# Graph attention encoder-decoder block with a final adjacency propagation over 4096 nodes

A Trainium2 kernel in raw Bass, and a series of changes to it. Each change is traced through the code, then its result is given.

Eight passes, four for the encoder and four for the decoder, each treat one pair of heads and one chunk of 2048 columns, walking 32 tiles of 128 nodes through a ring of four SBUF slots. SP brings adjacency tiles (as fp32 in passes 0 and 2, where DVE converts them to 8-bit masks kept in `adj8`, and as masks in the other passes), ACT computes tanh and exp, DVE applies the mask, and the sums gather in the eight PSUM banks of `ps`. Tiles in `KEPT` are written to `e_d` as fp16 high and low parts in the encoder and reloaded in the decoder. After each encoder pass DVE evacuates `ps` and the denominators travel through DRAM to be inverted; batch norm and the encoder MLP come before the decoder passes, and the decoder MLP, layer norm and a PE loop over eight adjacency groups follow them. All engines run their own streams and are ordered only by counted semaphores.

## The inputs

The reference program's inputs, by name, type and shape:

~~~text
x: float32 [4096, 256]
adj: float32 [4096, 4096]
L0_gnn_W: float32 [4, 64, 64]
L0_gnn_V: float32 [4, 2, 64, 1]
L0_gnn_enc_bn_gamma: float32 [256]
L0_gnn_enc_bn_beta: float32 [256]
L0_gnn_enc_mlp_W: float32 [256, 256]
L0_gnn_enc_mlp_b: float32 [256]
L0_gnn_enc_mlp_bn_gamma: float32 [256]
L0_gnn_enc_mlp_bn_beta: float32 [256]
L0_gnn_dec_mlp_W: float32 [256, 256]
L0_gnn_dec_mlp_b: float32 [256]
L0_gnn_dec_mlp_bn_gamma: float32 [256]
L0_gnn_dec_mlp_bn_beta: float32 [256]
~~~

## The kernel

This version passes the check below. Parts that the changes do not touch are left out, as marked.

~~~python
from contextlib import ExitStack
import concourse.bass as bass
from concourse import mybir
ALU = mybir.AluOpType
ACT = mybir.ActivationFunctionType
F32 = mybir.dt.float32
F16 = mybir.dt.float16
F8 = mybir.dt.float8e4
ds = bass.ds
P = 128
N = 4096
F = 256
H = 4
D = F // H
NT = N // P
NB = F // P
HP = 2
CH = 2048
NCH = N // CH
BK = 512
NC = N // BK
PASSES = NCH * NB
RING = 4
CYCLE = 8
ITS = NT // CYCLE
EPS_BN = 1e-6
EPS_LN = 1e-5
EPS_NORM = 1e-12
TINY = 1e-30
SCALE = 2048.0
KEPT = [1, 5]
SPLIT = [3, 7]
MADE = [u for u in range(CYCLE) if u not in KEPT]
ALL = list(range(CYCLE))
GI = 512
NG = N // GI
GT = GI // P
def build(nc, xT, x, adjT, W, WT, V, enc_g, enc_b, encm_WT, encm_bias, encm_g, encm_b,
          decm_WT, decm_bias, decm_g, decm_b, out):
    adj8 = nc.dram_tensor("adj8", [N, N // 4], F32, kind="Internal").ap()
    f1_d = nc.dram_tensor("f1_d", [H, N], F32, kind="Internal").ap()
    e_d = nc.dram_tensor("e_d", [PASSES * ITS * len(KEPT) * P, 2 * HP * CH], F16, kind="Internal").ap()
    den_d = nc.dram_tensor("den_d", [H, N], F32, kind="Internal").ap()
    rec_d = nc.dram_tensor("rec_d", [H, N], F32, kind="Internal").ap()
    with ExitStack() as ctx:
        def sb(name, shape, dt=F32):
            return ctx.enter_context(nc.sbuf_tensor(name, shape, dt))
        def sem(name):
            return ctx.enter_context(nc.semaphore(name))
# ... lines 50 to 76 left out
        ps = ctx.enter_context(nc.psum_tensor("ps", [P, 8, BK], F32))
# ... lines 78 to 114 left out
        def first_visit(p):
            return p in (0, NB)
        def visit(p):
            return sum(first_visit(q) for q in range(p))
        def reload(p):
            return p - visit(p)
        def chunk(p):
            return (p % PASSES) // NB
        def pair(p):
            return p % NB
        def tile_of(it, u):
            return it * CYCLE + u
        def first_it(it):
            return isinstance(it, int) and it == 0
        def very_first(p, it, u):
            return p == 0 and first_it(it) and u < RING
        def computed(p):
            return ALL if p < PASSES else MADE
        def in_slot(p, u):
            return [v for v in computed(p) if v % RING == u % RING]
        def made(p, it, u):
            if p < PASSES:
                return NT * p + tile_of(it, u) + 1
            return NT * PASSES + len(MADE) * (ITS * (p - PASSES) + it) + MADE.index(u) + 1
        def kept(p, it, u):
            return len(KEPT) * (ITS * (p % PASSES) + it) + KEPT.index(u) + 1
        def splits(p, it, u):
            return len(SPLIT) * (ITS * (p - PASSES) + it) + SPLIT.index(u) + 1
        def loads(p, it, u):
            if p < PASSES:
                return reload(p) * NT // RING + it * CYCLE // RING + u // RING + 1
            us = in_slot(p, u)
            return reload(PASSES) * NT // RING + len(us) * (ITS * (p - PASSES) + it) + us.index(u) + 1
        def loaded(p, it, u):
            us = [v for v in KEPT if v % RING == u % RING]
            return len(us) * (ITS * (p - PASSES) + it) + us.index(u) + 1
        def before(p, it, u, us=None):
            mine = us(p, u) if us else [u % RING, u % RING + RING]
            if mine.index(u):
                return p, it, mine[mine.index(u) - 1]
            if first_it(it):
                return p - 1, ITS - 1, (us(p - 1, u) if us else mine)[-1]
            return p, it - 1, mine[-1]
        def halves(tiles, h=HP - 1):
            return HP * (tiles - 1) + h + 1
        def hi_lo(p):
            if p < PASSES - 1:
                return agg[:, 0, CH:N].bitcast(F16), agg[:, 1, CH:N].bitcast(F16)
            return stage[:, 0, :].bitcast(F16), stage[:, 1, :].bitcast(F16)
        def evacuations(p):
            return 4 * (p + 1) if p < PASSES else 4 * PASSES + 2 * (p + 1 - PASSES)
        def held(eng):
            eng.sem_inc(s["held"], 1)
        block = ctx.enter_context(nc.Block())
        @block.sync
        def _(sp):
# ... lines 171 to 182 left out
                    sp.dma_start(cols[:, :, k], v.rearrange("(b p) -> p b", p=P)).then_inc(s["cols_in"], 16)
            sp.dma_start(wenc[:, :, :], encm_WT.rearrange("(b p) o -> p b o", p=P)).then_inc(s["mlp_in"], 16)
            sp.dma_start(wdec[:, :, :], decm_WT.rearrange("(b p) o -> p b o", p=P)).then_inc(s["mlp_in"], 16)
            def store_f1(c):
                sp.wait_ge(s["f1_copied"], (c + 1) * NC // NCH)
                sp.dma_start(f1_d[:, c * CH:(c + 1) * CH], f1row[:, c * CH:(c + 1) * CH])\
                    .then_inc(s["f1_stored"], 16)
                sp.wait_ge(s["f1_stored"], 16 * (c + 1))
            def load_f1(p):
                for h in range(HP):
                    src = f1_d[pair(p) * HP + h:pair(p) * HP + h + 1, chunk(p) * CH:(chunk(p) + 1) * CH]
                    sp.dma_start(f1b[:, p % 2, h, :], src.to_broadcast([P, CH])).then_inc(f1_in[p % 2], 16)
            def next_f1(p):
                if 1 <= p and p + 1 < 2 * PASSES:
                    sp.wait_ge(s["tanh_done"], halves(made(p - 1, ITS - 1, CYCLE - 1)))
                    load_f1(p + 1)
            store_f1(0)
            load_f1(0)
            load_f1(1)
            def load_adj(p, it, u):
                sp.dma_start(stage[:, u % 2, :], adjT[ds(tile_of(it, u) * P, P), chunk(p) * CH:(chunk(p) + 1) * CH])\
                    .then_inc(stage_in[u % 2], 16)
            def bring_adj(p, it, us=ALL):
                if first_it(it) and us[0] == 0:
                    load_adj(p, 0, 0)
                    load_adj(p, 0, 1)
                    if p == 0:
                        store_f1(1)
                for u in us:
                    n = tile_of(it, u)
                    sp.wait_ge(s["mask_conv"], visit(p) * NT + n + 1)
                    if not (isinstance(it, int) and it == ITS - 1 and u + 2 >= CYCLE):
                        load_adj(p, it, u + 2)
                    sp.dma_start(adj8[ds(n * P, P), chunk(p) * CH // 4:(chunk(p) + 1) * CH // 4],
                                 mask_w[:, u % RING, :]).then_inc(adj_stored[u % RING], 16)
                    if u - 1 in KEPT:
                        store_e(p, it, u - 1)
            def load_masks(p, it, us=ALL):
                for u in us:
                    n = tile_of(it, u)
                    if u in computed(p):
                        if first_visit(p - 1) and first_it(it) and u < RING:
                            sp.wait_ge(adj_stored[u], 16 * visit(p) * NT // RING)
                        sp.wait_ge(s["p_ready"], halves(made(*before(p, it, u, in_slot))))
                        sp.dma_start(mask_w[:, u % RING, :], adj8[ds(n * P, P), chunk(p) * CH // 4:(chunk(p) + 1) * CH // 4])\
                            .then_inc(mask_in[u % RING], 16)
                    else:
                        load_e(p, it, u)
                    if p < PASSES:
                        if u - RING in KEPT:
                            store_e(p, it, u - RING)
                        if u == CYCLE - 1:
                            for v in KEPT:
                                if v >= RING:
                                    store_e(p, it, v)
            def store_e(p, it, u):
                k = kept(p, it, u)
                for a, (made_it, stored) in enumerate((("hi_split", "hi_stored"), ("lo_split", "lo_stored"))):
                    sp.wait_ge(s[made_it], k)
                    sp.dma_start(e_d[ds((k - 1) * P, P), a * HP * CH:(a + 1) * HP * CH], hi_lo(p)[a])\
                        .then_inc(s[stored], 16)
            def load_e(p, it, u):
                sp.wait_ge(s["e_used"], halves(NT * p + tile_of(it, u) - RING + 1))
                sp.dma_start(ering16[:, u % RING, :], e_d[ds((kept(p, it, u) - 1) * P, P), :])\
                    .then_inc(e_loaded[u % RING], 16)
            def spread_den(p):
                sp.wait_ge(s["evacuated"], evacuations(p))
                for h in range(HP):
                    sp.dma_start(den_d[pair(p) * HP + h:pair(p) * HP + h + 1, chunk(p) * CH:(chunk(p) + 1) * CH],
                                 rden[D * h:D * h + 1, :]).then_inc(s["den_stored"], 16)
                sp.wait_ge(s["den_stored"], 32 * (p + 1))
                for h in range(HP):
                    src = den_d[pair(p) * HP + h, chunk(p) * CH:(chunk(p) + 1) * CH]
                    sp.dma_start(dsm[D * h:D * h + D, :], src.rearrange("(q c) -> q c", c=32))\
                        .then_inc(s["den_in"], 16)
            def spread_rec(p):
                sp.wait_ge(s["rec_made"], 2 * (p + 1))
                for h in range(HP):
                    dst = rec_d[pair(p) * HP + h, chunk(p) * CH:(chunk(p) + 1) * CH]
                    sp.dma_start(dst.rearrange("(q c) -> q c", c=32), rsm[D * h:D * h + D, :])\
                        .then_inc(s["rec_stored"], 16)
                sp.wait_ge(s["rec_stored"], 32 * (p + 1))
                load_rec(p)
            def load_rec(p):
                for h in range(HP):
                    src = rec_d[pair(p) * HP + h:pair(p) * HP + h + 1, chunk(p) * CH:(chunk(p) + 1) * CH]
                    sp.dma_start(rden[D * h:D * h + D, :], src.to_broadcast([D, CH])).then_inc(s["rden_in"], 16)
            for p in range(2 * PASSES):
                tiles = bring_adj if first_visit(p) else load_masks
                if p == PASSES:
                    tiles(p, 0, [u for u in MADE if u < RING])
                    spread_den(p - 1)
                    spread_rec(p - 1)
                    for stored in ("hi_stored", "lo_stored"):
                        sp.wait_ge(s[stored], 16 * kept(p - 1, ITS - 1, KEPT[-1]))
                    tiles(p, 0, [u for u in KEPT if u < RING])
                    next_f1(p)
                    tiles(p, 0, ALL[RING:])
                else:
                    head = NB if first_visit(p) else RING
                    tiles(p, 0, ALL[:head])
                    if 1 <= p < PASSES:
                        spread_den(p - 1)
                    if p > PASSES:
                        sp.wait_ge(s["agg_done"], p - 1)
                        load_rec(p - 1)
                    next_f1(p)
                    tiles(p, 0, ALL[head:CYCLE - 2])
                    if 1 <= p < PASSES:
                        spread_rec(p - 1)
                    tiles(p, 0, ALL[CYCLE - 2:])
                with sp.Fori(1, ITS - 1) as it:
                    tiles(p, it)
                tiles(p, ITS - 1)
            sp.wait_ge(s["agg_done"], 2 * PASSES - 1)
            load_rec(2 * PASSES - 1)
            sp.wait_ge(s["e_used"], halves(2 * PASSES * NT))
            sp.dma_start(xn, x.rearrange("(t p) f -> p t f", p=P)).then_inc(s["xn_in"], 16)
            sp.wait_ge(s["agg_done"], 2 * PASSES)
            adj_v = adj8.rearrange("(t p) n -> p t n", p=P)
            def load_group(g, slot):
                sp.dma_start(adjg_w[:, slot, :, :], adj_v[:, :, ds(g * (GI // 4), GI // 4)]).then_inc(adjg_in[slot], 16)
            def store_group(g):
                for k in range(GT):
                    sp.wait_ge(s["y_ready"], GT * g + k + 1)
                    sp.dma_start(out[ds(g * GI + k * P, P), :], ybuf[:, k, :]).then_inc(out_free[k], 16)
            load_group(0, 0)
            load_group(1, 1)
            with sp.Fori(0, NG // 2 - 1) as gg:
                for v in range(2):
                    sp.wait_ge(s["u_full"], GT * (2 * gg + v + 1))
                    load_group(2 * gg + v + 2, v)
                    store_group(2 * gg + v)
            for g in range(NG - 2, NG):
                store_group(g)
            for k in range(GT):
                sp.wait_ge(out_free[k], 16 * NG + 16)
        @block.gpsimd
        def _(pool):
# ... lines 322 to 326 left out
            pool.affine_select(out=ident[:, :], in_=ident[:, :], compare_op=ALU.not_equal, fill=1.0,
                               base=0, pattern=[[-1, P]], channel_multiplier=1).then_inc(s["ident_set"], 1)
            pool.memset(vx[:, :, :, :], 1.0).then_inc(s["ones_set"], 1)
            pool.memset(ones16[:, :], 1.0).then_inc(s["ones_set"], 1)
            pool.memset(eps[:, 0:1], EPS_BN).then_inc(s["ones_set"], 1)
            pool.memset(eps[:, 1:2], EPS_LN).then_inc(s["ones_set"], 1)
            pool.wait_ge(s["ones_set"], 4)
            def steps(p, it):
                for u in ALL:
                    n = tile_of(it, u)
                    if not very_first(p, it, u):
                        pool.wait_ge(s["e_used"], halves(NT * p + n - RING + 1))
                    v = vals[:, ds(n, 1), pair(p) * P:(pair(p) + 1) * P].rearrange("p a c -> p (a c)")
                    w, w16 = vx[:, u % RING, :, :], vx16[:, u % RING, :]
# ... lines 341 to 361 left out
            for p in range(2 * PASSES):
                if p == 0:
                    pool.wait_ge(s["xw_free"], NT)
                if p == PASSES:
                    pool.wait_ge(s["e_used"], halves(NT * PASSES))
                    pool.memset(vx[:, :, :, :], 0.0).then_inc(s["vx_zero"], 1)
                    pool.wait_ge(s["vx_zero"], 1)
# ... lines 369 to 373 left out
        def _(act):
            def slot_free(p, it, u, h):
                if very_first(p, it, u):
                    if u < 2:
                        act.wait_ge(s["xw_free"], u + 1)
                    else:
                        act.wait_ge(s["xw_free"], NT)
                        act.wait_ge(s["f1_copied"], NC)
                    return
                q, jt, v = before(p, it, u)
                if q >= PASSES and v in SPLIT:
                    act.wait_ge(s["split_done"], halves(splits(q, jt, v), h))
                    return
                if q >= PASSES and v in KEPT:
                    h = HP - 1
                act.wait_ge(s["e_used"], halves(NT * q + tile_of(jt, v) + 1, h))
                if q < PASSES and v in KEPT:
                    act.wait_ge(s["lo_split"], kept(q, jt, v))
            def steps(p, it, us=ALL):
                for u in us:
                    if u in computed(p):
                        for h in range(HP):
                            k = pair(p) * HP + h
                            slot_free(p, it, u, h)
                            act.activation(ering[:, u % RING, h * CH:(h + 1) * CH], f1b[:, p % 2, h, :], ACT.Tanh,
                                           bias=f2h[:, ds(tile_of(it, u), 1), k], scale=0.5)\
                                .then_inc(s["tanh_done"], 1)
                        for h in range(HP):
                            e = ering[:, u % RING, h * CH:(h + 1) * CH]
                            act.wait_ge(s["tanh_done"], halves(made(p, it, u), h))
                            act.activation(e, e, ACT.Exp, scale=0.5).then_inc(s["e_ready"], 1)
            def elu_parts(k, v, full, free, room, bank, tmp, slot, bias):
                act.wait_ge(s[full], k + 1)
                if isinstance(k, int) and k == 0:
                    for stored in ("hi_stored", "lo_stored"):
                        act.wait_ge(s[stored], 16 * kept(PASSES - 1, ITS - 1, KEPT[-1]))
                if not (isinstance(k, int) and k < 4):
                    act.wait_ge(s[room], k - 3)
                b = cols[:, v % 2, bias:bias + 1] if bias is not None else 0.0
                act.activation(tmp[:, 0, slot + v, :], ps[:, bank + v, :], ACT.Exp, bias=b)
                act.activation(tmp[:, 1, slot + v, :], ps[:, bank + v, :], ACT.Relu, bias=b).then_inc(s[free], 1)
            def bn_sqrt(k):
                act.wait_ge(s["bn_mv"], k + 1)
                act.activation(bnc[:, k, :, 0], mv[:, :, 1], ACT.Sqrt, bias=eps[:, 0:1]).then_inc(s["bn_sd"], 1)
            def encoder():
                def piece(c, v):
                    for o in range(NB):
                        elu_parts(2 * c + o, 2 * v + o, "z_full", "z_free", "h_ready", 0, tmp_enc, 0, 2)
                for c in range(2):
                    piece(c, c)
                with act.Fori(1, NC // 2) as i:
                    for v in range(2):
                        piece(2 * i + v, v)
                bn_sqrt(1)
                with act.Fori(0, 2) as i:
                    for v in range(NC):
                        act.wait_ge(s["tr_full"], NC * i + v + 1)
                        act.activation(vals[:, ds(2 * (NC * i + v), 2), :].rearrange("p a f -> p (a f)"),
                                       ps[:, v, :], ACT.Copy).then_inc(s["tr_copied"], 1)
            def decoder():
                def y_piece(c, v):
                    for o in range(NB):
                        elu_parts(2 * c + o, 2 * v + o, "y_full", "y_free", "yc_ready", 4, tmp_dec, 4, None)
                def z_piece(c, v):
                    for o in range(NB):
                        elu_parts(2 * NC + 2 * c + o, 2 * v + o, "z_full", "z_free", "h_ready", 0, tmp_dec, 0, 5)
# ... lines 440 to 455 left out
            def ln_sqrt(g):
                act.wait_ge(s["ln_aggr"], 8 * (g + 1))
                act.activation(lnsd[:, 8 * g:8 * g + 8, 0], lnmv[:, 8 * g:8 * g + 8, 1], ACT.Sqrt,
                               bias=eps[:, 1:2]).then_inc(s["ln_sd"], 1)
            def hi(g):
                act.wait_ge(s["x1_done"], 8 * (g + 1))
                act.activation(x1s[:, 8 * g:8 * g + 8, 0:F], vals[:, 8 * g:8 * g + 8, :], ACT.Copy)\
                    .then_inc(s["hi_made"], 1)
            def lo(g):
                act.wait_ge(s["d_made"], g + 1)
                act.activation(x1s[:, 8 * g:8 * g + 8, F:2 * F], dtmp[:, 8 * (g % 2):8 * (g % 2) + 8, :],
                               ACT.Copy, scale=SCALE).then_inc(s["lo_made"], 1)
# ... lines 468 to 509 left out
        def _(dve):
# ... lines 511 to 531 left out
            def masks(p, it, us=ALL):
                for u in us:
                    if u not in computed(p):
                        continue
                    n = tile_of(it, u)
                    slot = u % RING
                    if first_visit(p):
                        dve.wait_ge(stage_in[u % 2], 16 * (visit(p) * NT // 2 + it * CYCLE // 2 + u // 2 + 1))
                        if not very_first(p, it, u):
                            dve.wait_ge(adj_stored[slot], 16 * (visit(p) * NT // RING + it * CYCLE // RING + u // RING))
                        held(dve)
                        dve.tensor_copy(mask[:, slot, :], stage[:, u % 2, :], saturate=False)\
                            .then_inc(s["mask_conv"], 1)
                        dve.wait_ge(s["mask_conv"], visit(p) * NT + n + 1)
                    else:
                        dve.wait_ge(mask_in[slot], 16 * loads(p, it, u))
                    for h in range(HP):
                        e = ering[:, slot, h * CH:(h + 1) * CH]
                        dve.wait_ge(s["e_ready"], halves(made(p, it, u), h))
                        held(dve)
                        if p < PASSES:
                            dve.tensor_tensor(e, e, mask[:, slot, :], ALU.mult).then_inc(s["p_ready"], 1)
                        else:
                            dve.scalar_tensor_tensor(out=e, in0=e, scalar=SCALE, in1=mask[:, slot, :],
                                                     op0=ALU.mult, op1=ALU.mult).then_inc(s["p_ready"], 1)
                    if p < PASSES and u in KEPT:
                        keep(p, it, u)
                    if p >= PASSES and u in SPLIT and not (p == PASSES and first_it(it) and u < RING):
                        split(p, it, u)
# ... lines 561 to 577 left out
            def split(p, it, u):
# ... lines 579 to 582 left out
                for h, (e, hi, lo) in enumerate(parts):
                    dve.wait_ge(s["p_ready"], halves(made(p, it, u), h))
                    if q >= PASSES:
                        dve.wait_ge(s["e_used"], halves(NT * q + tile_of(jt, v) + 1, h))
                    dve.tensor_copy(hi, e).then_inc(s["split_step"], 1)
                for h, (e, hi, lo) in enumerate(parts):
                    dve.wait_ge(s["split_step"], halves(k, h))
                    dve.tensor_tensor(lo, e, hi, ALU.subtract).then_inc(s["split_done"], 1)
            def evacuate(p):
                if p == PASSES - 2:
                    for stored in ("hi_stored", "lo_stored"):
                        dve.wait_ge(s[stored], 16 * kept(p, ITS - 1, KEPT[-1]))
                for h in range(HP):
                    dve.wait_ge(s["e_used"], halves(NT * (p + 1), h))
                    rows = slice(D * h, D * h + D)
                    a = agg[rows, pair(p), chunk(p) * CH:(chunk(p) + 1) * CH].rearrange("p (k n) -> p k n", k=4)
                    banks = slice(4 * h, 4 * h + 4)
                    if p < PASSES:
                        dve.tensor_copy(a, ps[0:D, banks, :]).then_inc(s["evacuated"], 1)
                        dve.tensor_copy(rden[D * h:D * h + 1, :].rearrange("p (k n) -> p k n", k=4),
                                        ps[D:D + 1, banks, :]).then_inc(s["evacuated"], 1)
                    else:
                        k = HP * (p - PASSES) + h + 1
                        dve.tensor_scalar(a, ps[D * (1 - h):D * (1 - h) + D, banks, :], 1.0 / SCALE, None, ALU.mult)\
                            .then_inc(s["u_step"], 1)
                        dve.wait_ge(s["u_step"], k)
                        dve.tensor_tensor(a, ps[rows, banks, :], a, ALU.add).then_inc(s["evacuated"], 1)
            def reciprocals(p):
                dve.wait_ge(s["den_in"], 32 * (p + 1))
                dve.tensor_scalar(dsm[:, :], dsm[:, :], TINY, None, ALU.max).then_inc(s["rec_made"], 1)
                dve.wait_ge(s["rec_made"], 2 * p + 1)
                dve.reciprocal(rsm[:, :], dsm[:, :]).then_inc(s["rec_made"], 1)
            def normalise(p):
                dve.wait_ge(s["rden_in"], 32 * (p + 1))
                dve.wait_ge(s["evacuated"], evacuations(p))
                a = agg[:, pair(p), chunk(p) * CH:(chunk(p) + 1) * CH]
                if p < PASSES:
                    dve.tensor_tensor(a, a, rden[:, :], ALU.mult).then_inc(s["agg_done"], 1)
                    dve.wait_ge(s["agg_done"], p + 1)
                    for k in range(4):
                        c = chunk(p) * 4 + k
                        last = dve.bn_stats(stats[:, pair(p), c, :], agg[:, pair(p), c * BK:(c + 1) * BK])
                    return last
                dve.scalar_tensor_tensor(out=a, in0=a, scalar=1.0 / SCALE, in1=rden[:, :], op0=ALU.mult,
                                         op1=ALU.mult).then_inc(s["agg_done"], 1)
            step = [0]
            def link(ins):
                step[0] += 1
                ins.then_inc(s["bn_step"], 1)
                dve.wait_ge(s["bn_step"], step[0])
            def bn_coefficients(k, gamma, beta):
                for b in range(NB):
                    last = dve.bn_aggr(mv[:, b, :], stats[:, b, :, :].rearrange("p c s -> p (c s)"))
                last.then_inc(s["bn_mv"], 1)
                dve.wait_ge(s["bn_mv"], k + 1)
                dve.wait_ge(s["bn_sd"], k + 1)
                c = bnc[:, k, :, :]
                link(dve.reciprocal(c[:, :, 1], c[:, :, 0]))
                link(dve.tensor_tensor(c[:, :, 1], c[:, :, 1], cols[:, :, gamma], ALU.mult))
                link(dve.tensor_tensor(c[:, :, 2], mv[:, :, 0], c[:, :, 1], ALU.mult))
                link(dve.tensor_tensor(c[:, :, 3], cols[:, :, beta], c[:, :, 2], ALU.subtract))
            def h_piece(base, c, v, tmp, src, dst):
                for o in range(NB):
                    k, slot = base + 2 * c + o, 2 * v + o
                    cc = ds(c * BK, BK)
                    e, r = tmp[:, 0, slot, :], tmp[:, 1, slot, :]
                    dve.wait_ge(s["z_free"], k + 1)
                    dve.scalar_tensor_tensor(out=r, in0=e, scalar=1.0, in1=r, op0=ALU.min, op1=ALU.add)\
                        .then_inc(s["elu_step"], 1)
                    dve.wait_ge(s["z_full"], base + 2 * c + 2)
                    dve.wait_ge(s["elu_step"], 2 * k + 1)
                    dve.scalar_tensor_tensor(out=dst[:, o, cc], in0=r, scalar=-1.0, in1=src[:, o, cc],
                                             op0=ALU.add, op1=ALU.add).then_inc(s["elu_step"], 1)
                    dve.wait_ge(s["elu_step"], 2 * k + 2)
                    dve.bn_stats(stats[:, o, ds(c, 1), :], dst[:, o, cc]).then_inc(s["h_ready"], 1)
            def yc_piece(c, v):
                for o in range(NB):
                    k, slot = 2 * c + o, 4 + 2 * v + o
                    e, r = tmp_dec[:, 0, slot, :], tmp_dec[:, 1, slot, :]
                    dve.wait_ge(s["y_free"], k + 1)
                    dve.scalar_tensor_tensor(out=r, in0=e, scalar=1.0, in1=r, op0=ALU.min, op1=ALU.add)\
                        .then_inc(s["y_step0"], 1)
                    dve.wait_ge(s["y_step0"], k + 1)
                    dve.tensor_scalar(yc[:, o, ds(c * BK, BK)], r, -1.0, None, ALU.add).then_inc(s["yc_ready"], 1)
            def encoder():
                bn_coefficients(0, 0, 1)
                for cc in (slice(0, BK), slice(BK, N)):
                    for b in range(NB):
                        dve.tensor_scalar(agg[:, b, cc], agg[:, b, cc], bnc[:, 0, b, 1:2], bnc[:, 0, b, 3:4],
                                          ALU.mult, ALU.add).then_inc(s["xn_ready"], 1)
                dve.wait_ge(s["xn_ready"], 2 * NB)
                with dve.Fori(0, NC // 2) as i:
                    for v in range(2):
                        h_piece(0, 2 * i + v, v, tmp_enc, agg, agg)
                dve.wait_ge(s["h_ready"], 2 * NC)
                bn_coefficients(1, 3, 4)
                for c in range(NC):
                    for b in range(NB):
                        a = agg[:, b, c * BK:(c + 1) * BK]
                        dve.tensor_scalar(a, a, bnc[:, 1, b, 1:2], bnc[:, 1, b, 3:4], ALU.mult, ALU.add)\
                            .then_inc(s["em_ready"], 1)
            for p in range(2 * PASSES):
# ... lines 685 to 689 left out
                    normalise(p - 1).then_inc(s["stats_done"], 1)
                    dve.wait_ge(s["stats_done"], 1)
                    dve.wait_ge(s["cols_in"], 16 * 8)
                    encoder()
                    for u in SPLIT:
                        if u < RING:
                            split(p, 0, u)
                else:
                    masks(p, 0, (0,))
                    if p:
                        evacuate(p - 1)
                    masks(p, 0, (1, 2, 3))
                masks(p, 0, (4,))
                if 1 <= p < PASSES:
                    reciprocals(p - 1)
                masks(p, 0, (5, 6, 7))
                masks(p, 1)
                if p >= 1 and p != PASSES:
                    normalise(p - 1)
                with dve.Fori(2, ITS) as it:
                    masks(p, it)
            evacuate(2 * PASSES - 1)
            normalise(2 * PASSES - 1)
            yc_piece(0, 0)
            with dve.Fori(0, NC // 2 - 1) as i:
                for v in range(2):
                    yc_piece(2 * i + v + 1, (v + 1) % 2)
                    h_piece(2 * NC, 2 * i + v, v, tmp_dec, yc, agg)
# ... lines 718 to 722 left out
            def sums(g):
                def tile_stats(j):
                    dve.wait_ge(s["sum_ready"], j + 1)
                    for t in range(2 * j, 2 * j + 2):
                        last = dve.bn_stats(lnst[:, t, :], vals[:, t, :])
                    return last
                for j in range(4 * g, 4 * g + 4):
                    dve.wait_ge(s["tr_full"], NT // 2 + j + 1)
                    dve.tensor_tensor(vals[:, 2 * j:2 * j + 2, :].rearrange("p a f -> p (a f)"), ps[:, j % 8, :],
                                      xn[:, 2 * j:2 * j + 2, :].rearrange("p a f -> p (a f)"), ALU.add)\
                        .then_inc(s["sum_ready"], 1)
                    if j > 4 * g:
                        tile_stats(j - 1)
                link(tile_stats(4 * g + 3))
                for t in range(8 * g, 8 * g + 8):
                    dve.bn_aggr(lnmv[:, t, :], lnst[:, t, :]).then_inc(s["ln_aggr"], 1)
            def norm(g):
                dve.wait_ge(s["ln_sd"], g + 1)
                t8 = slice(8 * g, 8 * g + 8)
                dve.reciprocal(lnsd[:, t8, 1], lnsd[:, t8, 0]).then_inc(s["ln_rec"], 1)
                dve.wait_ge(s["ln_rec"], g + 1)
                dve.wait_ge(s["ln_aggr"], 8 * (g + 1))
                for t in range(8 * g, 8 * g + 8):
                    dve.tensor_scalar(vals[:, t, :], vals[:, t, :], lnmv[:, t, 0:1], lnsd[:, t, 1:2],
                                      ALU.subtract, ALU.mult).then_inc(s["x1_done"], 1)
            def rest(g):
                t8 = slice(8 * g, 8 * g + 8)
                dve.wait_ge(s["hi_made"], g + 1)
                if g >= 2:
                    dve.wait_ge(s["lo_made"], g - 1)
                dve.tensor_tensor(dtmp[:, 8 * (g % 2):8 * (g % 2) + 8, :], vals[:, t8, :], x1s[:, t8, 0:F],
                                  ALU.subtract).then_inc(s["d_made"], 1)
            dve.wait_ge(s["xn_in"], 16)
            sums(0)
            sums(1)
            norm(0)
            sums(2)
            norm(1)
            rest(0)
            sums(3)
            norm(2)
            rest(1)
            norm(3)
            rest(2)
            rest(3)
            for k in range(GT):
                dve.memset(ybuf[:, k, 0:1], 0.0).then_inc(out_free[k], 16)
            dve.memset(degs[:, :, :], 0.0).then_inc(s["u_free"], GT)
            with dve.Fori(0, NG) as g:
                for k in range(GT):
                    r = GT * g + k
                    d = degs[:, k, :]
                    dve.wait_ge(s["lo_scaled"], r + 1)
                    dve.tensor_tensor(utmp[:, k, :], ps[:, k, 0:F], utmp[:, k, :], ALU.add)\
                        .then_inc(s["deg_step"], 1)
                    dve.wait_ge(s["deg_sqrt"], r + 1)
                    dve.tensor_copy(d[:, 1:2], ps[:, 4 + k, 0:1]).then_inc(s["u_free"], 1)
                    dve.tensor_scalar(d[:, 2:3], d[:, 0:1], EPS_NORM, None, ALU.max).then_inc(s["deg_step"], 1)
                    dve.wait_ge(s["deg_step"], 7 * r + 2)
                    dve.reciprocal(d[:, 3:4], d[:, 2:3]).then_inc(s["deg_step"], 1)
                    dve.wait_ge(s["deg_step"], 7 * r + 3)
                    dve.tensor_scalar(d[:, 4:5], d[:, 3:4], 1.0, None, ALU.add).then_inc(s["deg_step"], 1)
                    dve.wait_ge(s["deg_step"], 7 * r + 4)
                    dve.wait_ge(s["u_free"], GT + r + 1)
                    dve.tensor_tensor(d[:, 5:6], d[:, 4:5], d[:, 1:2], ALU.mult).then_inc(s["deg_step"], 1)
                    dve.wait_ge(s["deg_step"], 7 * r + 5)
# ... lines 789 to 792 left out
                    dve.scalar_tensor_tensor(out=utmp[:, k, :], in0=utmp[:, k, :], scalar=d[:, 6:7],
                                             in1=vals[:, ds(r, 1), :].rearrange("p a f -> p (a f)"),
                                             op0=ALU.mult, op1=ALU.add).then_inc(s["y_step"], 1)
                    dve.wait_ge(s["y_step"], 3 * r + 1)
                    dve.bn_stats(lnst[:, k, :], utmp[:, k, :]).then_inc(s["y_step"], 1)
# ... lines 798 to 800 left out
                    dve.wait_ge(s["y_sqrt"], r + 1)
                    dve.reciprocal(lnsd[:, k, 1:2], degs[:, k, 7:8]).then_inc(s["fin_step"], 1)
                    dve.wait_ge(s["fin_step"], r + 1)
                    dve.wait_ge(out_free[k], 16 * g + 16)
# ... lines 805 to 807 left out
        def _(pe):
            pe.wait_ge(s["w_in"], 16 * 4 * H)
            for b in range(NB):
                last = pe.matmul(ps[:, 0, b * 2 * H:(b + 1) * 2 * H], wtbd[:, b, :], vbd[:, b, :],
                                 start=True, stop=True)
            last.then_inc(s["wv_done"], 1)
            pe.wait_ge(s["wv_copied"], 1)
            def f1_rows(c):
# ... lines 816 to 819 left out
                for b in range(NB):
                    last = pe.matmul(ps[0:H, c % 4, :], wm[:, b, P:P + H], xTs[:, b, c * BK:(c + 1) * BK],
                                     start=(b == 0), stop=(b == NB - 1))
                last.then_inc(s["f1_full"], 1)
            for c in range(4):
                f1_rows(c)
# ... lines 826 to 870 left out
            def z_chunk(w, src, c, base):
                for o in range(NB):
                    k = base + 2 * c + o
                    if k >= 4:
                        pe.wait_ge(s["z_free"], k - 3)
                    for b in range(NB):
                        last = pe.matmul(ps[:, k % 4, :], w[:, b, o * P:(o + 1) * P],
                                         src[:, b, c * BK:(c + 1) * BK], start=(b == 0), stop=(b == NB - 1))
                    last.then_inc(s["z_full"], 1)
            def transposes(c, bank):
                for q in range(2):
                    for t in range(2):
                        for b in range(NB):
                            n = 4 * c + 2 * q + t
                            last = pe.transpose(ps[:, bank + q, t * F + b * P:t * F + (b + 1) * P],
                                                agg[:, b, n * P:(n + 1) * P], ident[:, :])
                    last.then_inc(s["tr_full"], 1)
            for p in range(2 * PASSES):
                if p == PASSES:
# ... lines 890 to 892 left out
                    for c in range(NC):
                        pe.wait_ge(s["xn_ready"], NB if c == 0 else 2 * NB)
                        z_chunk(wenc, agg, c, 0)
                    pe.wait_ge(s["z_free"], 2 * NC)
                    for c in range(NC):
                        pe.wait_ge(s["em_ready"], 2 * c + 2)
# ... lines 899 to 906 left out
            def y_chunk(c):
                pe.wait_ge(s["agg_done"], 2 * PASSES if c >= NC // NCH else 2 * PASSES - NB)
                for o in range(NB):
                    k = 2 * c + o
                    if k >= 4:
                        pe.wait_ge(s["y_free"], k - 3)
                    pe.matmul(ps[:, 4 + k % 4, :], wtbd[:, o, :], agg[:, o, c * BK:(c + 1) * BK],
                              start=True, stop=True).then_inc(s["y_full"], 1)
# ... lines 915 to 917 left out
            for c in range(NC):
                pe.wait_ge(s["yc_ready"], 2 * c + 2)
                z_chunk(wdec, yc, c, 2 * NC)
                if c + 2 < NC:
                    y_chunk(c + 2)
            pe.wait_ge(s["z_free"], 4 * NC)
            pe.wait_ge(s["y_free"], 2 * NC)
            for c in range(NC):
                pe.wait_ge(s["emb_ready"], 2 * c + 2)
                if c >= 4:
                    pe.wait_ge(s["sum_ready"], 2 * (c - 3))
                transposes(c, 2 * (c % 4))
            with pe.Fori(0, NG // 2) as gg:
                for v in range(2):
                    g = 2 * gg + v
                    pe.wait_ge(adjg_in[v], 16 * (gg + 1))
                    for k in range(GT):
                        pe.wait_ge(s["u_free"], GT * g + k + 1)
                        held(pe)
                        for t in range(NT):
                            if k == 0 and t % 8 == 0:
                                pe.wait_ge(s["lo_made"], t // 8 + 1)
                            w = adjg[:, v, t, k * P:(k + 1) * P]
                            pe.matmul(ps[:, 4 + k, 0:2], w, ones16[:, :], start=(t == 0), stop=(t == NT - 1))
                            last = pe.matmul(ps[:, k, :], w, x1s[:, t, :], start=(t == 0), stop=(t == NT - 1))
                        last.then_inc(s["u_full"], 1)
def kernel(x, adj, L0_gnn_W, L0_gnn_V, L0_gnn_enc_bn_gamma, L0_gnn_enc_bn_beta, L0_gnn_enc_mlp_W,
           L0_gnn_enc_mlp_b, L0_gnn_enc_mlp_bn_gamma, L0_gnn_enc_mlp_bn_beta, L0_gnn_dec_mlp_W,
           L0_gnn_dec_mlp_b, L0_gnn_dec_mlp_bn_gamma, L0_gnn_dec_mlp_bn_beta):
    import numpy as np
    import concourse.bacc as bacc
    from concourse.bass_utils import run_bass_kernel_spmd
    x, adj, W = np.asarray(x), np.asarray(adj), np.asarray(L0_gnn_W)
    host = {
        "xT": x.T, "x": x, "adjT": adj.T, "W": W, "WT": W.transpose(0, 2, 1), "V": L0_gnn_V,
        "enc_g": L0_gnn_enc_bn_gamma, "enc_b": L0_gnn_enc_bn_beta,
        "encm_WT": np.asarray(L0_gnn_enc_mlp_W).T, "encm_bias": L0_gnn_enc_mlp_b,
        "encm_g": L0_gnn_enc_mlp_bn_gamma, "encm_b": L0_gnn_enc_mlp_bn_beta,
        "decm_WT": np.asarray(L0_gnn_dec_mlp_W).T, "decm_bias": L0_gnn_dec_mlp_b,
        "decm_g": L0_gnn_dec_mlp_bn_gamma, "decm_b": L0_gnn_dec_mlp_bn_beta,
    }
    nc = bacc.Bacc("TRN2", target_bir_lowering=False, num_devices=1)
    arrays, args = {}, []
    for name, a in host.items():
        a = np.ascontiguousarray(a)
        arrays[f"in_{name}"] = a
        args.append(nc.dram_tensor(f"in_{name}", a.shape, mybir.dt.from_np(a.dtype), kind="ExternalInput").ap())
    out = nc.dram_tensor("out", [N, F], F32, kind="ExternalOutput").ap()
    build(nc, *args, out)
    r = run_bass_kernel_spmd(nc, [arrays], core_ids=[0])
    return r.results[0]["out"]
~~~

## The check

Each version is built for the chip and then run in the instruction-level simulator with its race detector on. The run must end, and the outputs must be finite and agree with the reference within bounds. A version can fail by a data race (a PSUM bank conflict among them), a semaphore race, a deadlock, NaN or inf, wrong values, a read of memory that it has not written, or a refusal by the build. The simulator fills memory that was never written with NaN and refuses most reads of bytes that still belong to an earlier tile.

## Change 1, to the kernel above

~~~diff
--- before.py
+++ after.py
@@ -642,28 +642,33 @@
                 link(dve.tensor_tensor(c[:, :, 2], mv[:, :, 0], c[:, :, 1], ALU.mult))
                 link(dve.tensor_tensor(c[:, :, 3], cols[:, :, beta], c[:, :, 2], ALU.subtract))
             def h_piece(base, c, v, tmp, src, dst):
+                k = base + 2 * c
+                cc = ds(c * BK, BK)
                 for o in range(NB):
-                    k, slot = base + 2 * c + o, 2 * v + o
-                    cc = ds(c * BK, BK)
-                    e, r = tmp[:, 0, slot, :], tmp[:, 1, slot, :]
-                    dve.wait_ge(s["z_free"], k + 1)
+                    e, r = tmp[:, 0, 2 * v + o, :], tmp[:, 1, 2 * v + o, :]
+                    dve.wait_ge(s["z_free"], k + o + 1)
                     dve.scalar_tensor_tensor(out=r, in0=e, scalar=1.0, in1=r, op0=ALU.min, op1=ALU.add)\
                         .then_inc(s["elu_step"], 1)
-                    dve.wait_ge(s["z_full"], base + 2 * c + 2)
-                    dve.wait_ge(s["elu_step"], 2 * k + 1)
-                    dve.scalar_tensor_tensor(out=dst[:, o, cc], in0=r, scalar=-1.0, in1=src[:, o, cc],
-                                             op0=ALU.add, op1=ALU.add).then_inc(s["elu_step"], 1)
-                    dve.wait_ge(s["elu_step"], 2 * k + 2)
+                dve.wait_ge(s["z_full"], k + 2)
+                for o in range(NB):
+                    dve.wait_ge(s["elu_step"], 2 * k + o + 1)
+                    dve.scalar_tensor_tensor(out=dst[:, o, cc], in0=tmp[:, 1, 2 * v + o, :], scalar=-1.0,
+                                             in1=src[:, o, cc], op0=ALU.add, op1=ALU.add)\
+                        .then_inc(s["elu_step"], 1)
+                for o in range(NB):
+                    dve.wait_ge(s["elu_step"], 2 * k + NB + o + 1)
                     dve.bn_stats(stats[:, o, ds(c, 1), :], dst[:, o, cc]).then_inc(s["h_ready"], 1)
             def yc_piece(c, v):
+                k = 2 * c
                 for o in range(NB):
-                    k, slot = 2 * c + o, 4 + 2 * v + o
-                    e, r = tmp_dec[:, 0, slot, :], tmp_dec[:, 1, slot, :]
-                    dve.wait_ge(s["y_free"], k + 1)
+                    e, r = tmp_dec[:, 0, 4 + 2 * v + o, :], tmp_dec[:, 1, 4 + 2 * v + o, :]
+                    dve.wait_ge(s["y_free"], k + o + 1)
                     dve.scalar_tensor_tensor(out=r, in0=e, scalar=1.0, in1=r, op0=ALU.min, op1=ALU.add)\
                         .then_inc(s["y_step0"], 1)
-                    dve.wait_ge(s["y_step0"], k + 1)
-                    dve.tensor_scalar(yc[:, o, ds(c * BK, BK)], r, -1.0, None, ALU.add).then_inc(s["yc_ready"], 1)
+                for o in range(NB):
+                    dve.wait_ge(s["y_step0"], k + o + 1)
+                    dve.tensor_scalar(yc[:, o, ds(c * BK, BK)], tmp_dec[:, 1, 4 + 2 * v + o, :], -1.0, None,
+                                      ALU.add).then_inc(s["yc_ready"], 1)
             def encoder():
                 bn_coefficients(0, 0, 1)
                 for cc in (slice(0, BK), slice(BK, N)):
~~~

The change regroups `h_piece` and `yc_piece` so that each arithmetic step is issued for both values of `o` before the next step, with the semaphore thresholds renumbered to match. Two things are to be checked: whether each `elu_step` and `y_step0` threshold covers the write that the following instruction reads, and whether `agg` is overwritten in `encoder` only after the matmuls counted by `z_full` have read it.

Each piece adds four to `elu_step`, so with `k = base + 2 * c` the count is 2k when a piece begins; the encoder's eight pieces leave 32, twice the decoder's `base` of 16. The first loop raises it to 2k+1 and 2k+2, and the second waits for `2 * k + o + 1`, the write of the `tmp` slot it reads. Its own writes give 2k+3 and 2k+4, and `bn_stats` waits for `2 * k + NB + o + 1`. In `yc_piece` the count starts at k, rises to k+1 and k+2, and the wait is `k + o + 1`. VectorE's queue is strict FIFO, so each threshold names the write meant.

For every `o`, `z_chunk(wenc, agg, c, 0)` reads both halves of column block c and raises `z_full` on its last matmul, reaching 2c+2 after the chunk. `dve.wait_ge(s["z_full"], k + 2)` asks for 2c+2 in the encoder and stands before the first write to `dst`; the loop above it writes only `tmp`. Matmuls complete in program order, as the Trainium skill's TensorE page states, so all four have read the block before it changes.

Verdict: it passes the check.

Result: the version passed the check.

## Change 2, on top of change 1

~~~diff
--- before.py
+++ after.py
@@ -772,7 +772,6 @@
             rest(3)
             for k in range(GT):
                 dve.memset(ybuf[:, k, 0:1], 0.0).then_inc(out_free[k], 16)
-            dve.memset(degs[:, :, :], 0.0).then_inc(s["u_free"], GT)
             with dve.Fori(0, NG) as g:
                 for k in range(GT):
                     r = GT * g + k
@@ -932,20 +931,30 @@
                 if c >= 4:
                     pe.wait_ge(s["sum_ready"], 2 * (c - 3))
                 transposes(c, 2 * (c % 4))
-            with pe.Fori(0, NG // 2) as gg:
+            def row_tile(v, k, tiles):
+                for t in tiles:
+                    w = adjg[:, v, t, k * P:(k + 1) * P]
+                    pe.matmul(ps[:, 4 + k, 0:2], w, ones16[:, :], start=(t == 0), stop=(t == NT - 1))
+                    last = pe.matmul(ps[:, k, :], w, x1s[:, t, :], start=(t == 0), stop=(t == NT - 1))
+                return last
+            def group(v, g, gg):
+                pe.wait_ge(adjg_in[v], 16 * (gg + 1))
+                for k in range(GT):
+                    pe.wait_ge(s["u_free"], GT * g + k + 1)
+                    held(pe)
+                    row_tile(v, k, range(NT)).then_inc(s["u_full"], 1)
+            pe.wait_ge(adjg_in[0], 16)
+            pe.wait_ge(s["u_free"], GT)
+            for b in range(NT // 8):
+                pe.wait_ge(s["lo_made"], b + 1)
+                for k in range(GT):
+                    last = row_tile(0, k, range(8 * b, 8 * b + 8))
+                    if b == NT // 8 - 1:
+                        last.then_inc(s["u_full"], 1)
+            group(1, 1, 0)
+            with pe.Fori(1, NG // 2) as gg:
                 for v in range(2):
-                    g = 2 * gg + v
-                    pe.wait_ge(adjg_in[v], 16 * (gg + 1))
-                    for k in range(GT):
-                        pe.wait_ge(s["u_free"], GT * g + k + 1)
-                        held(pe)
-                        for t in range(NT):
-                            if k == 0 and t % 8 == 0:
-                                pe.wait_ge(s["lo_made"], t // 8 + 1)
-                            w = adjg[:, v, t, k * P:(k + 1) * P]
-                            pe.matmul(ps[:, 4 + k, 0:2], w, ones16[:, :], start=(t == 0), stop=(t == NT - 1))
-                            last = pe.matmul(ps[:, k, :], w, x1s[:, t, :], start=(t == 0), stop=(t == NT - 1))
-                        last.then_inc(s["u_full"], 1)
+                    group(v, 2 * gg + v, gg)
 def kernel(x, adj, L0_gnn_W, L0_gnn_V, L0_gnn_enc_bn_gamma, L0_gnn_enc_bn_beta, L0_gnn_enc_mlp_W,
            L0_gnn_enc_mlp_b, L0_gnn_enc_mlp_bn_gamma, L0_gnn_enc_mlp_bn_beta, L0_gnn_dec_mlp_W,
            L0_gnn_dec_mlp_b, L0_gnn_dec_mlp_bn_gamma, L0_gnn_dec_mlp_bn_beta):
~~~

The change takes the first adjacency group out of the PE loop, running its four row tiles interleaved over blocks of eight `t`, and deletes the `memset` of `degs`. Two things are to be checked: whether the eight accumulations open at once in `ps` keep separate banks until they finish, and whether `u_free` reaches the counts that PE and DVE wait for, with `ps` free by then.

`ps` is `[P, 8, BK]` in fp32 with `BK = 512`, so each index of its second dimension is one 2 KiB bank. Row tile `k` uses banks `k` and `4 + k`, eight banks for four row tiles. `start=(t == 0)` occurs only in block `b = 0`, and a starting matmul clears bits in its own bank alone. The interleaved accumulations stay separate.

`u_free` had two sources: the deleted `memset`, worth `GT` = 4, and `dve.tensor_copy(d[:, 1:2], ps[:, 4 + k, 0:1])`, worth 1 per row tile. PE now meets `pe.wait_ge(s["u_free"], GT)` before its first adjacency matmul, with the count at 0. The copy for `r = 0` stands behind `dve.wait_ge(s["lo_scaled"], r + 1)`, the only wait guarding DVE's read of that row tile's sums in `ps[:, k, 0:F]`; it therefore stands for sums PE has not started.

PE needs the copies, and the copies need PE's matmuls: the circle is closed and nothing moves. Behind it lies a second shortfall never reached: after its first copy DVE waits for `GT + r + 1` = 5 with 1 counted.

Verdict: it deadlocks.

Result: the version deadlocked.

~~~text
DeadlockException: Deadlock detected!
simulate(): machine quiescent with 10 timeline(s) still parked — deadlock:
  Core 0: PE waits for DVE, DVE waits for ACT, ACT waits for PE.
  The program has branches, so an instruction said to be still to come may never run.
  Core 0: PE is stuck at I-14212 (EventSemaphore, just before kernel.py:937): u_free (Sem162) is 0 and must be >= 4. DVE I-10433 (TensorCopy, kernel.py:783) would add 1, but comes 1 instruction after I-10431, where DVE is stuck; 3 more instructions would add to it.
  Core 0: DVE is stuck at I-10431 (TensorTensor, kernel.py:780): lo_scaled (Sem163) is 0 and must be >= 1. ACT I-6975 (Activation, kernel.py:503) would add 1, but ACT is stuck at it; 3 more instructions would add to it.
[cut]
~~~

## Change 3, on top of change 1

~~~diff
--- before.py
+++ after.py
@@ -765,6 +765,7 @@
             norm(1)
             rest(0)
             sums(3)
+            dve.memset(degs[:, :, :], 0.0).then_inc(s["u_free"], GT)
             norm(2)
             rest(1)
             norm(3)
@@ -772,7 +773,6 @@
             rest(3)
             for k in range(GT):
                 dve.memset(ybuf[:, k, 0:1], 0.0).then_inc(out_free[k], 16)
-            dve.memset(degs[:, :, :], 0.0).then_inc(s["u_free"], GT)
             with dve.Fori(0, NG) as g:
                 for k in range(GT):
                     r = GT * g + k
@@ -932,20 +932,30 @@
                 if c >= 4:
                     pe.wait_ge(s["sum_ready"], 2 * (c - 3))
                 transposes(c, 2 * (c % 4))
-            with pe.Fori(0, NG // 2) as gg:
+            def row_tile(v, k, tiles):
+                for t in tiles:
+                    w = adjg[:, v, t, k * P:(k + 1) * P]
+                    pe.matmul(ps[:, 4 + k, 0:2], w, ones16[:, :], start=(t == 0), stop=(t == NT - 1))
+                    last = pe.matmul(ps[:, k, :], w, x1s[:, t, :], start=(t == 0), stop=(t == NT - 1))
+                return last
+            def group(v, g, gg):
+                pe.wait_ge(adjg_in[v], 16 * (gg + 1))
+                for k in range(GT):
+                    pe.wait_ge(s["u_free"], GT * g + k + 1)
+                    held(pe)
+                    row_tile(v, k, range(NT)).then_inc(s["u_full"], 1)
+            pe.wait_ge(adjg_in[0], 16)
+            pe.wait_ge(s["u_free"], GT)
+            for b in range(NT // 8):
+                pe.wait_ge(s["lo_made"], b + 1)
+                for k in range(GT):
+                    last = row_tile(0, k, range(8 * b, 8 * b + 8))
+                    if b == NT // 8 - 1:
+                        last.then_inc(s["u_full"], 1)
+            group(1, 1, 0)
+            with pe.Fori(1, NG // 2) as gg:
                 for v in range(2):
-                    g = 2 * gg + v
-                    pe.wait_ge(adjg_in[v], 16 * (gg + 1))
-                    for k in range(GT):
-                        pe.wait_ge(s["u_free"], GT * g + k + 1)
-                        held(pe)
-                        for t in range(NT):
-                            if k == 0 and t % 8 == 0:
-                                pe.wait_ge(s["lo_made"], t // 8 + 1)
-                            w = adjg[:, v, t, k * P:(k + 1) * P]
-                            pe.matmul(ps[:, 4 + k, 0:2], w, ones16[:, :], start=(t == 0), stop=(t == NT - 1))
-                            last = pe.matmul(ps[:, k, :], w, x1s[:, t, :], start=(t == 0), stop=(t == NT - 1))
-                        last.then_inc(s["u_full"], 1)
+                    group(v, 2 * gg + v, gg)
 def kernel(x, adj, L0_gnn_W, L0_gnn_V, L0_gnn_enc_bn_gamma, L0_gnn_enc_bn_beta, L0_gnn_enc_mlp_W,
            L0_gnn_enc_mlp_b, L0_gnn_enc_mlp_bn_gamma, L0_gnn_enc_mlp_bn_beta, L0_gnn_dec_mlp_W,
            L0_gnn_dec_mlp_b, L0_gnn_dec_mlp_bn_gamma, L0_gnn_dec_mlp_bn_beta):
~~~

The change takes the first adjacency group out of the PE loop, running its row tiles interleaved over blocks of eight `t`, and moves the `degs` `memset` to just after `sums(3)`. Two things are to be checked: whether the moved `u_free` increment comes after the last read of the `ps` banks that the first group overwrites, and whether the interleaved accumulations stay intact until `u_full` is raised.

Before the first group, `ps` is last read in `sums`, which takes `ps[:, j % 8, :]` for j = 0 to 15: banks 0 to 3 end in `sums(2)`, banks 4 to 7 in `sums(3)`. After its last read of `ps`, `sums(3)` calls `tile_stats(4 * g + 3)`, whose `sum_ready` wait is for 16, all sixteen reads. The `memset` is issued after that wait and adds 4, which `pe.wait_ge(s["u_free"], GT)` needs. ACT's earlier reads are covered by PE's waits for `z_free` and `y_free` before the transposes, and `norm` and `rest` leave `ps` alone. The banks are free.

Row tile `k` owns banks `k` and `4 + k`, eight in all. `start` is true only at t = 0, inside `b = 0`, and clears only its own bank. Block `b` waits for `lo_made` at b+1, which covers `x1s` tiles 8b to 8b+7. In this group `u_full` rises only in block 3, on the matmul with t = 31; matmuls complete in program order, so both banks are finished then, and the rest of block 3 writes only banks of larger `k`. `group(1, 1, 0)` waits for counts 5 to 8, four plus one copy per row tile.

Verdict: it passes the check.

Result: the version passed the check.

## Change 4, on top of change 3

~~~diff
--- before.py
+++ after.py
@@ -704,10 +704,9 @@
                     if p:
                         evacuate(p - 1)
                     masks(p, 0, (1, 2, 3))
-                masks(p, 0, (4,))
+                masks(p, 0, (4, 5, 6, 7))
                 if 1 <= p < PASSES:
                     reciprocals(p - 1)
-                masks(p, 0, (5, 6, 7))
                 masks(p, 1)
                 if p >= 1 and p != PASSES:
                     normalise(p - 1)
~~~

The change issues `masks` for tiles 4 to 7 of a pass's first iteration in one call and places `reciprocals(p - 1)` after it. Two things are to be checked: whether `rden` is complete before `normalise(p - 1)` reads it, and whether SP can issue the loads that tiles 6 and 7 wait for without first needing `rec_made` from `reciprocals(p - 1)`.

`load_rec` adds 16 to `rden_in` for each of two halves, and `normalise(p - 1)` waits for 32p. `spread_rec(p - 1)` calls `load_rec` only after `rec_stored` reaches 32p, which itself follows `rec_made` at 2p. So `rden` is complete before it is read, wherever `reciprocals` stands ahead of `normalise`.

`first_visit` holds for passes 0 and 2, so pass 1 is the first to run `load_masks`, with `head` 4. SP issues tiles 0 to 3, `spread_den(0)`, `next_f1(1)`, tiles 4 and 5, then `spread_rec(0)`, and only then `ALL[CYCLE - 2:]`, tiles 6 and 7. `spread_rec(0)` opens with `sp.wait_ge(s["rec_made"], 2 * (p + 1))`, a wait for 2. Only `reciprocals` raises `rec_made`, and pass 0 makes no such call, so the count is 0.

DVE now runs `masks(p, 0, (4, 5, 6, 7))` first. Tile 6 uses slot 2, and `loads(1, 0, 6)` is 0 + 0 + 1 + 1 = 2, so it waits for 32 where tile 2's load gave 16. The missing load sits behind SP's wait for `rec_made`, and `reciprocals(0)` sits behind DVE's wait for that load. Neither advances.

Verdict: it deadlocks.

Result: the version deadlocked.

~~~text
DeadlockException: Deadlock detected!
simulate(): machine quiescent with 37 timeline(s) still parked — deadlock:
  Core 0: DVE waits for SP, SP waits for DVE.
  The program has branches, so an instruction said to be still to come may never run.
  Core 0: DVE is stuck at I-7610 (EventSemaphore, just before kernel.py:553): mask_in2 (Sem183) is 16 and must be >= 32. SP I-362 (DMACopy, kernel.py:227) would add 16, but comes 4 instructions after I-356, where SP is stuck; 34 more instructions would add to it.
  Core 0: SP is stuck at I-356 (DMACopy, ke
~~~

## Change 5, to the kernel above

~~~diff
--- before.py
+++ after.py
@@ -28,8 +28,8 @@
 EPS_NORM = 1e-12
 TINY = 1e-30
 SCALE = 2048.0
-KEPT = [1, 5]
-SPLIT = [3, 7]
+KEPT = [0, 3, 6]
+SPLIT = [2, 5]
 MADE = [u for u in range(CYCLE) if u not in KEPT]
 ALL = list(range(CYCLE))
 GI = 512
@@ -192,37 +192,36 @@
                 for h in range(HP):
                     src = f1_d[pair(p) * HP + h:pair(p) * HP + h + 1, chunk(p) * CH:(chunk(p) + 1) * CH]
                     sp.dma_start(f1b[:, p % 2, h, :], src.to_broadcast([P, CH])).then_inc(f1_in[p % 2], 16)
-            def next_f1(p):
-                if 1 <= p and p + 1 < 2 * PASSES:
-                    sp.wait_ge(s["tanh_done"], halves(made(p - 1, ITS - 1, CYCLE - 1)))
-                    load_f1(p + 1)
             store_f1(0)
             load_f1(0)
             load_f1(1)
-            def load_adj(p, it, u):
-                sp.dma_start(stage[:, u % 2, :], adjT[ds(tile_of(it, u) * P, P), chunk(p) * CH:(chunk(p) + 1) * CH])\
-                    .then_inc(stage_in[u % 2], 16)
             def bring_adj(p, it, us=ALL):
-                if first_it(it) and us[0] == 0:
-                    load_adj(p, 0, 0)
-                    load_adj(p, 0, 1)
-                    if p == 0:
-                        store_f1(1)
                 for u in us:
                     n = tile_of(it, u)
-                    sp.wait_ge(s["mask_conv"], visit(p) * NT + n + 1)
-                    if not (isinstance(it, int) and it == ITS - 1 and u + 2 >= CYCLE):
-                        load_adj(p, it, u + 2)
-                    sp.dma_start(adj8[ds(n * P, P), chunk(p) * CH // 4:(chunk(p) + 1) * CH // 4],
-                                 mask_w[:, u % RING, :]).then_inc(adj_stored[u % RING], 16)
-                    if u - 1 in KEPT:
-                        store_e(p, it, u - 1)
+                    k = visit(p) * NT + n
+                    if not (very_first(p, it, u) and u < 2):
+                        sp.wait_ge(s["mask_conv"], k - 1)
+                    sp.dma_start(stage[:, u % 2, :], adjT[ds(n * P, P), chunk(p) * CH:(chunk(p) + 1) * CH])\
+                        .then_inc(stage_in[u % 2], 16)
+                    if u > 0:
+                        store_adj8(p, it, u - 1)
+                    if very_first(p, it, u) and u == 1:
+                        store_f1(1)
+                    if u - 2 in KEPT:
+                        store_e(p, it, u - 2)
+                    if u == CYCLE - 1:
+                        store_adj8(p, it, u)
+                        if u - 1 in KEPT:
+                            store_e(p, it, u - 1)
+            def store_adj8(p, it, u):
+                n = tile_of(it, u)
+                sp.wait_ge(s["mask_conv"], visit(p) * NT + n + 1)
+                sp.dma_start(adj8[ds(n * P, P), chunk(p) * CH // 4:(chunk(p) + 1) * CH // 4],
+                             mask_w[:, u % RING, :]).then_inc(adj_stored[u % RING], 16)
             def load_masks(p, it, us=ALL):
                 for u in us:
                     n = tile_of(it, u)
                     if u in computed(p):
-                        if first_visit(p - 1) and first_it(it) and u < RING:
-                            sp.wait_ge(adj_stored[u], 16 * visit(p) * NT // RING)
                         sp.wait_ge(s["p_ready"], halves(made(*before(p, it, u, in_slot))))
                         sp.dma_start(mask_w[:, u % RING, :], adj8[ds(n * P, P), chunk(p) * CH // 4:(chunk(p) + 1) * CH // 4])\
                             .then_inc(mask_in[u % RING], 16)
@@ -269,31 +268,34 @@
                     sp.dma_start(rden[D * h:D * h + D, :], src.to_broadcast([D, CH])).then_inc(s["rden_in"], 16)
             for p in range(2 * PASSES):
                 tiles = bring_adj if first_visit(p) else load_masks
+                if p == 1:
+                    for k in range(RING):
+                        sp.wait_ge(adj_stored[k], 16 * NT // RING)
+                if p == NB + 1:
+                    for k in range(RING):
+                        sp.wait_ge(adj_stored[k], 32 * NT // RING)
                 if p == PASSES:
-                    tiles(p, 0, [u for u in MADE if u < RING])
-                    spread_den(p - 1)
-                    spread_rec(p - 1)
+                    tiles(p, 0, (1, 2))
                     for stored in ("hi_stored", "lo_stored"):
                         sp.wait_ge(s[stored], 16 * kept(p - 1, ITS - 1, KEPT[-1]))
-                    tiles(p, 0, [u for u in KEPT if u < RING])
-                    next_f1(p)
-                    tiles(p, 0, ALL[RING:])
-                else:
-                    head = NB if first_visit(p) else RING
-                    tiles(p, 0, ALL[:head])
-                    if 1 <= p < PASSES:
-                        spread_den(p - 1)
-                    if p > PASSES:
-                        sp.wait_ge(s["agg_done"], p - 1)
-                        load_rec(p - 1)
-                    next_f1(p)
-                    tiles(p, 0, ALL[head:CYCLE - 2])
-                    if 1 <= p < PASSES:
-                        spread_rec(p - 1)
-                    tiles(p, 0, ALL[CYCLE - 2:])
-                with sp.Fori(1, ITS - 1) as it:
+                tiles(p, 0, (0, 3) if p == PASSES else ALL[:RING])
+                if 1 <= p <= PASSES:
+                    spread_den(p - 1)
+                if p == PASSES:
+                    spread_rec(p - 1)
+                tiles(p, 0, ALL[RING:])
+                if p == 0:
+                    store_f1(1)
+                if p > PASSES:
+                    sp.wait_ge(s["agg_done"], p - 1)
+                    load_rec(p - 1)
+                if 1 <= p < PASSES:
+                    spread_rec(p - 1)
+                if 1 <= p and p + 1 < 2 * PASSES:
+                    sp.wait_ge(s["tanh_done"], halves(made(p - 1, ITS - 1, CYCLE - 1)))
+                    load_f1(p + 1)
+                with sp.Fori(1, ITS) as it:
                     tiles(p, it)
-                tiles(p, ITS - 1)
             sp.wait_ge(s["agg_done"], 2 * PASSES - 1)
             load_rec(2 * PASSES - 1)
             sp.wait_ge(s["e_used"], halves(2 * PASSES * NT))
@@ -699,10 +701,9 @@
                     if p:
                         evacuate(p - 1)
                     masks(p, 0, (1, 2, 3))
-                masks(p, 0, (4,))
+                masks(p, 0, (4, 5, 6, 7))
                 if 1 <= p < PASSES:
                     reciprocals(p - 1)
-                masks(p, 0, (5, 6, 7))
                 masks(p, 1)
                 if p >= 1 and p != PASSES:
                     normalise(p - 1)
~~~

The change keeps three tiles per cycle instead of two, reorders the SP transfers and `reciprocals`, and calls `store_f1(1)` inside `bring_adj` and again after pass 0's first iteration. Two things are to be checked: whether the new SP and DVE orders never wait on each other in a circle, and whether every store to the second half of `f1_d` has landed before `load_f1(2)` reads it.

In passes 1 to 3 SP issues tiles 0 to 3, `spread_den(p - 1)`, tiles 4 to 7, then `spread_rec(p - 1)`. DVE runs `evacuate(p - 1)` after tile 0, tiles 1 to 7, then `reciprocals(p - 1)`. Tiles 4 to 7 are sent before SP waits for `rec_made`, and of DVE `spread_den` needs only `evacuate`; these orders form no circle.

`store_f1(c)` adds 16 to `f1_stored` and waits for `16 * (c + 1)`. It is called with 0, with 1 inside `bring_adj`, and with 1 again after `tiles(p, 0, ALL[RING:])`. The first two bring the count to 32. The third raises it to 48 but waits for 32, already met, so SP passes without its completion. For `load_f1(2)`, SP first waits in pass 1 for 128 on every `adj_stored`; the Trainium skill's DMA page states that a completion increment lands after every earlier write of its engine, and the later 128-partition stores use all sixteen engines, so the data has landed.

The increment to 48 remains. The kernel it starts from ends at 32, so none of its waits asks for more, and the diff adds none. The program ends with no engine ordered after that increment, a semaphore race.

Verdict: it fails with a semaphore race.

Result: the version failed with a semaphore race.

~~~text
SemaphoreRace: The program ends on core 0 but no engine of the core is ordered after these semaphore increments. Wait for each on core 0 before the program ends (a plain Pool drain also waits for Pool's own DMAs):
  semaphore $112 f1_stored: SP (I-136) (incremented it to 48)
~~~
